# A change to a kernel

A Trainium2 kernel in raw Bass. Each change is traced through the code before it is run; then its result is given, and at the end why.

## The kernel

This version passes the check below. Parts that the changes do not touch are left out, as marked.

~~~python
from contextlib import ExitStack
import numpy as np
import concourse.bass as bass
from concourse import mybir
F32 = mybir.dt.float32
F32R = mybir.dt.float32r
BF16 = mybir.dt.bfloat16
U32 = mybir.dt.uint32
I32 = mybir.dt.int32
U8 = mybir.dt.uint8
ALU = mybir.AluOpType
ACT = mybir.ActivationFunctionType
AX = mybir.AxisListType
P = 128
B, S, D = 4, 1024, 256
NCTX, DCTX = 77, 192
H, DH = 4, 64
PR = H // 2
TPB = S // P
QT = 4
QW = QT * P
NKT = TPB + 1
NCP = NCTX + 1
NK = S + NCP
VW = DH + 1
VP = 3 * DH
NSC = 3
E, TOPK, G, TG, CAP = 64, 8, 8, 4, 256
EG = E // G
I = 128
ROUTE_SCALE = 2.5
NTOK = B * S
DUMP = CAP
ROW = D + 1 + E
LN_EPS = 1e-5
RMS_EPS = 1e-8
BIG = 1e30
MAGIC = 0x5F3759DF
SIDE = 3
RING = 8
PLANES = 3
JOIN_PARTS = 4
W_FREE = (16, 22, 39)
W_BUFS = W_FREE[-1]
NPR = 3
KEY_PAIRS = (NKT + 1) // 2
NORMED = {(B - 1, 0): ((0, 2), (2, 4)), (B - 1, 1): ((0, 2), (2, 3), (3, 4))}
CHOSEN = {(B - 1, 0): ((0, 2), (2, 4))}
BY_QUERIES = ((B - 1, 1),)
def key_order(b):
    return (0, 1, 2, 3, 4, 5, 6, 7, TPB) if b == 0 else (4, 5, 6, 7, 0, 1, 2, 3, TPB)
COST = {"z": {"act": 0.6}, "ln_turn": {"pe": 0.25, "act": 0.95}, "qk": {"pe": 1.75, "act": 1.2},
# ... lines 53 to 63 left out
SCORES, VALUES, COPIES = {"pe": 0.95, "act": 1.2}, {"pe": 1.75}, {"act": 2.4}
SLOT = 2.4
STATS_PIECES = 9
CHOICE = ("gates", "group_sums", "groups", "mask_groups", "bar_groups", "best", "replace", "chosen",
          "count", "pos", "slots", "slot_ids", "weights", "scale_weights")
CHOICE_TIME = {"gates": 0.9, "group_sums": 2.2, "groups": 0.85, "mask_groups": 1.4, "bar_groups": 0.45,
               "best": 0.75, "replace": 1.2, "chosen": 0.45, "count": 0.9, "pos": 0.9, "slots": 1.4, "slot_ids": 0.4,
               "weights": 1.2, "scale_weights": 0.65}
ENGINES = ("pe", "act", "dve", "pool", "sp")
UNITS = {"ln_turn": (1, "act"), "qk": (1, "act"), "v": (1, "act"), "q_turn": (1, "act"), "k_turn": (1, "act"),
         "max": (2, "dve"), "max_ctx": (2, "dve"), "qb": (2, "act"), "proj": (1, "dve"), "hn_turn": (1, "act"),
         "logits": (1, "act"), "pos": (1, "dve")}
PATIENCE = 0.3
FILLS = 5
HALF_SCATTERS = 16 * QT * TOPK
PHASE = 2 * NKT * PR
KEY_PACE = 4
ROOM = 1
LAST_MAXIMA = ((0, 12), (17, 29), (33, 50))
LAST_ROUTES = ((0, 0, 37), (0, 2, 43), (1, 0, 56))
ROUTE_PACE = 6
START = -60
class Plan:
# ... lines 87 to 89 left out
        order = [(b, x, pr) for b in range(B) for x in range(2) for pr in range(PR)]
# ... lines 91 to 144 left out
    def fill(self, g, cost):
        for e, c in cost.items():
            at = g
            while c > 0:
                have = self.load.get((e, at), 0.0)
                part = min(c, max(SLOT - have, 0.0))
                self.load[(e, at)] = have + part
                c -= part
                at += 1
    def put(self, t, first, after=(), room=ROOM):
        first = max([first, self.newest.get(t[0], first)] + [self.at[k] + hop for k, hop in after])
        cost = COST[t[0]]
        def over(g):
            return max([0.0] + [self.load.get((e, g), 0.0) + c - SLOT for e, c in cost.items()])
        g = min(range(first, first + room + 1), key=over)
        self.slots.setdefault(g, []).append(t)
        for e, c in cost.items():
            self.load[(e, g)] = self.load.get((e, g), 0.0) + c
        self.at[t] = self.newest[t[0]] = g
        return g
    def chain(self, tasks, first, after=(), pace=0):
        for n, t in enumerate(tasks):
            self.put(t, first + int(pace * n), after)
            after = [(t, 0 if n + 1 < len(tasks) and set(COST[tasks[n + 1][0]]) == set(COST[t[0]]) else 1)]
        return after
    def scales(self, blk, first):
        self.chain([("scale", *blk, q) for q in range(2)], first + 1, pace=2)
    def stats(self, b, first):
        self.put(("x_next", b), first, [(("z", b - 1, TPB), 1)])
        self.chain([("stats", b, n) for n in range(STATS_PIECES)], first, [(("x_next", b), 4)])
# ... lines 175 to 207 left out
        after = [(("neg", *self.last_blk), 1)] if first > 0 else []
# ... lines 209 to 215 left out
    def route(self, half, first):
# ... lines 217 to 226 left out
        pace = 1.0 if half < (B - 2, 1) and x else 0.5
        for n in range(QT * TOPK):
            self.last_scatter = first + int(pace * n)
            self.slots.setdefault(self.last_scatter, []).append(("scat", b, x, n // TOPK, n % TOPK))
    def add(self, kind, *args):
        if kind == "scores":
            self.steps.append(args)
            if args[3] == 0:
                self.blocks.append(args[:3])
        self.tasks.append((kind, *args))
    def row_tasks(self, b, x, q0, q1):
        out = [("proj", b, x, t) for t in range(q0, q1)]
        out += [("hn_scale", b, x, n, q0, q1) for n in range(4)]
        out += [("hn", b, x, t) for t in range(q0, q1)]
        for t in range(q0, q1):
            out.append(("hn_turn", b, x, t))
            if t > q0:
                out.append(("logits", b, x, t - 1))
        return out + [("logits", b, x, q1 - 1)]
    def choice_tasks(self, b, x, q0, q1):
        return [(kind, b, x, q0, q1) for kind in CHOICE] + [("scat", b, x, q, k) for q in range(q0, q1)
                                                             for k in range(TOPK)]
    def route_tasks(self, b, x):
        out = [t for tiles in NORMED.get((b, x), ((0, QT),)) for t in self.row_tasks(b, x, *tiles)]
        last = out.index(("hn", b, x, QT - 1))
        out[last + 1:last + 1] = [("store", b, x), ("residual", b, 1) if x == 0 else ("residual", b + 1, 0)]
        for part in CHOSEN.get((b, x), ((0, QT),)):
            out += [(kind, b, x, *part) for kind in CHOICE]
        return out
    def normed_with(self, b, x, q):
        return next(k for k in NORMED.get((b, x), ((0, QT),)) if k[0] <= q < k[1])
    def needs(self, t):
        kind = t[0]
        def made(b, j, each=NKT, of=1):
            return each * b + key_order(b).index(j) // of
        def tile_at(at):
            return at // NKT, key_order(at // NKT)[at % NKT]
        if kind in ("z", "ln_turn", "qk", "v", "q_turn", "k_turn"):
            b, j = t[1:]
            at, pair = made(b, j), made(b, j, KEY_PAIRS, 2)
            two_before = tile_at(at - 2) if at >= 2 else None
            mine = key_order(b).index(j) // 2
        if kind == "z":
# ... lines 270 to 373 left out
        elif kind == "hn":
            b, x, q = t[1:]
            yield "act", 0.42, [("hn_scale", b, x, 3, *self.normed_with(b, x, q), "dve")] + (
                [("scat", b - 1, x, QT - 1, TOPK - 1, "pool", 3.5)] if b else [])
        elif kind == "hn_turn":
            n = self.rank[t]
# ... lines 380 to 386 left out
        elif kind in CHOICE:
# ... lines 388 to 398 left out
            if kind == "slot_ids" and b and not q0:
                done.append(("scat", b - 1, x, QT - 1, TOPK - 1, "pool", 3.5))
            yield "dve", CHOICE_TIME[kind] * (0.36 + 0.16 * (q1 - q0)), done
        elif kind == "scat":
# ... lines 403 to 443 left out
    def behind(self, t, e):
        if t == ("residual", 0, 0) and e == "pool":
            return [("qb", 0, 0, 0, "act")]
        if t == ("stats", 1, 0):
            return [("neg", 0, 0, 0, "dve")]
        if e == "pe" and t[0] == "max" and t[1:4] == (0, 0, 0) and t[5] == 0:
            return [("ln_turn", 0, TPB, "pe")]
        if e == "pe" and t[0] in ("max", "max_ctx") and t[1:4] == (0, 0, 1):
            return [("qb", 0, 0, 0, "pe")]
        return []
    def paced(self, b, x, q, k):
        if (b, x) < (B - 2, 0):
            return NKT * PR * (2 * b + x + 2) + (TOPK * q + k) // 2
    def normed(self, at):
        b, pair = at // KEY_PAIRS, at % KEY_PAIRS
        return ("norm_q" if pair < KEY_PAIRS - 1 else "norm", b, pair, "pool")
    def schedule(self):
# ... lines 461 to 482 left out
        self.order = {e: [] for e in ENGINES}
        banks = [None] * SIDE
        filled = 0
        self.units = []
        def ready(e, n, t, time, done):
            at = free[e]
            for k in done:
# ... lines 490 to 492 left out
                if k not in end:
                    return None
                at = max(at, end[k] + late)
            if e == "pe" and t[0] in UNITS:
                for i in range(UNITS[t[0]][0]):
                    last = banks[(filled + i) % SIDE]
                    if last:
                        if last not in end:
                            return None
                        at = max(at, end[last] + 0.06)
            return at
        best = {}
        while any(queues[e] for e in ENGINES):
            for e in ENGINES:
                if e in best:
                    continue
                can = [(ready(e, *k[-1]), k[-1]) for k in queues[e].values()]
                can = [k for k in can if k[0] is not None]
                if can:
                    soon = min(k[0] for k in can)
                    best[e] = min((k for k in can if k[0] <= soon + PATIENCE), key=lambda k: k[1][0])
            e = min(best, key=lambda k: best[k][0])
            at, (n, t, time, done) = best[e]
            queues[e][t[0]].pop()
            if not queues[e][t[0]]:
                del queues[e][t[0]]
            free[e] = end[(*t, e)] = at + time
            self.order[e].append(t)
            if e == "pe" and t[0] in UNITS:
                count, by = UNITS[t[0]]
                for i in range(count):
                    banks[filled % SIDE] = (*t, by)
                    filled += 1
                self.units += [t] if count == 1 else [(*t, i) for i in range(count)]
            best = {}
        self.end = end
def build(nc, a, out):
    with ExitStack() as ctx:
        def sem(name):
            return ctx.enter_context(nc.semaphore(name))
        slot_rows = nc.dram_tensor("slot_rows", [E * CAP, ROW], F32).ap()
        sums = [nc.dram_tensor(f"sum{n}", [NTOK + DUMP, D], F32).ap() for n in range(1, PLANES)]
        names = ["x_loaded", "ctx_loaded", "wqkv_in", "wkvx_in", "qk_g_in", "misc_in", "mask_loaded", "mask_made", "ctx_masked",
                 "const_made", "empty_made", "pads_made", "filled", "vec_step", "pool_step", "stats_done", "z_made", "unit_full",
                 "emptied_act", "emptied_vec", "squares_summed", "rs_made", "normed", "hi_made", "lo_made", "ql_made",
                 "kb_copied0", "kb_copied1", "neg_made", "scores_full", "probs_made", "values_done",
                 "o_copied", "o_scaled", "xres_loaded", "xres_based", "x2_stored", "hn_scaled", "hn_made", "sel_made",
                 "slots_made", "rows_made", "scattered0", "scattered1",
                 *[f"w_early{n}" for n in range(3)], *[f"w_loaded{n}" for n in range(W_BUFS)],
                 *[f"x_in{n}" for n in range(RING)], "rows_turned", "turned_copied", "gate_up", "silu_made", "h_made",
                 "y_full", "y_made", *[f"added{n}" for n in range(PLANES)], *[f"sums{n}_in" for n in range(JOIN_PARTS)],
                 *[f"out{n}_in" for n in range(JOIN_PARTS)], "summed", "stored_out"]
        program(nc, a, out, slot_rows, sums, {n: sem(n) for n in names}, ctx)
def rsqrt(v, link, x, shifted, y, t, pieces=range(4)):
    if 0 in pieces:
        link(v.tensor_scalar(shifted, x.bitcast(U32), 1, None, ALU.logical_shift_right))
        link(v.tensor_scalar(y.bitcast(I32), shifted, -1.0, float(MAGIC), ALU.mult, ALU.add))
    for n in pieces:
        if n > 0:
            link(v.scalar_tensor_tensor(t, y, -0.5, y, ALU.mult, ALU.mult))
            link(v.tensor_tensor(t, t, x, ALU.mult))
            link(v.scalar_tensor_tensor(y, t, 1.5, y, ALU.add, ALU.mult))
def layernorm_stats(v, link, s, m, b, piece):
    eps_v, scale, scale2, half, shifted = (m[n] for n in ("st_v", "ln_s", "st_r", "st_t", "st_i"))
    mean, var = m["mv"][:, :, 0], m["mv"][:, :, 1]
    lat = slice(0, TPB)
    if piece < 3:
# ... lines 560 to 572 left out
    elif piece == 4:
        link(v.tensor_scalar(eps_v[:], var, LN_EPS, None, ALU.add))
        rsqrt(v, link, eps_v[:], shifted[:], scale[:], half[:], (0, 1))
    elif piece == 5:
        rsqrt(v, link, eps_v[:], shifted[:], scale[:], half[:], (2, 3))
    elif piece == 6:
        link(v.tensor_tensor(eps_v[:, lat], scale[:, lat], scale[:, lat], ALU.mult))
        link(v.tensor_tensor(eps_v[:, lat], eps_v[:, lat], var[:, lat], ALU.mult))
        link(v.tensor_scalar(eps_v[:, lat], eps_v[:, lat], LN_EPS, None, ALU.add))
        rsqrt(v, link, eps_v[:, lat], shifted[:, lat], scale2[:, lat], half[:, lat], (0,))
    elif piece == 7:
        rsqrt(v, link, eps_v[:, lat], shifted[:, lat], scale2[:, lat], half[:, lat], (1, 2))
    else:
        rsqrt(v, link, eps_v[:, lat], shifted[:, lat], scale2[:, lat], half[:, lat], (3,))
        link(v.tensor_tensor(scale[:, lat], scale[:, lat], scale2[:, lat], ALU.mult))
        v.scalar_tensor_tensor(m["ln_nb"][:], mean, -1.0, scale[:], ALU.mult, ALU.mult).then_inc(s["stats_done"], 1)
def program(nc, a, out, slot_rows, sums, s, ctx):
    def sb(name, shape, dt=F32):
        return ctx.enter_context(nc.sbuf_tensor(name, shape, dt))
    with ExitStack() as first:
        def sb_first(name, shape, dt=F32):
            return first.enter_context(nc.sbuf_tensor(name, shape, dt))
        pool_mem = sb_first("pool", [P, PR * NKT * VP + TPB * D + 4 * 2 * D])
        K = [sb_first("K0", [P, H, NK], F32R), sb_first("K1", [P, H, NK], F32R)]
# ... lines 597 to 602 left out
        xres = sb_first("xres", [P, QT, D])
        sq = sb_first("sq", [P, 2, 2 * H, DH])
        st = sb_first("st", [P, 2, 2, H, 2 * DH], F32R)
        Kb = sb_first("Kb", [VW, H, NK], F32R)
        qbT = [sb_first("qbT0", [VW, 2, QW], F32R), sb_first("qbT1", [VW, 2, QW], F32R)]
        wqkv = sb_first("wqkv_s", [P, 2, 3 * D])
        wkvx = sb_first("wkvx_s", [DCTX // 2, 2, 2 * D])
        rows = [sb_first("rows0", [P, QT, ROW]), sb_first("rows1", [P, QT, ROW])]
        reused = (pool_mem, *K, Q0, *Q1, QL0, *QL1, V1, probs, oT, xres, sq, st, Kb, *qbT, wqkv, wkvx, *rows)
        sizes = [int(np.prod(k.shape[1:])) for k in reused]
    (pool_2, K0_2, K1_2, Q0_2, Q1a_2, Q1b_2, QL0_2, QL1a_2, QL1b_2, V1_2, probs_2, oT_2, xres_2, sq_2, st_2,
     Kb_2, qbT0_2, qbT1_2, wqkv_2, wkvx_2, rows0_2, rows1_2) = (
        sb(f"again{n}", [P, size]) for n, size in enumerate(sizes))
    wo = sb("wo_s", [P, PR, D])
    gate = sb("gate_s", [P, 2, E])
    gate_bias = sb("gate_bias_s", [P, E])
    bo = sb("bo_s", [P, D])
    ln_g, ln_b = sb("ln_g_s", [P, 2]), sb("ln_b_s", [P, 2])
    lx_g, lx_b = sb("lx_g_s", [DCTX // 2, 2]), sb("lx_b_s", [DCTX // 2, 2])
    qk_g = sb("qk_g_s", [P, 2 * DH])
    gam = sb("gam", [P, H, DH])
    ident = sb("ident", [P, P])
    tri = sb("tri", [P, P], BF16)
    ones = sb("ones_b", [P, P], BF16)
    slot_base = sb("slot_base", [P, E])
    token_id = sb("token_id", [P, TPB])
    x_at, raw_at = PR * NKT * VP, PR * NKT * VP + TPB * D
    V = [pool_mem[:, 0:x_at].rearrange("p (g t d) -> p g t d", g=PR, t=NKT), V1[:]]
    den = sb("den", [P, QW])
    xin = pool_mem[:, x_at:raw_at].rearrange("p (t d) -> p t d", t=TPB)
    xctx = sb("xctx", [NCTX, DCTX])
    mask_u8 = sb("mask_u8", [NCTX, B], U8)
    mask_bias = sb("mask_bias", [NCTX, B])
    kept, masked = sb("kept", [P, B, NCP], U8), sb("masked", [P, B, NCP], U8)
    ctx_first = sb("ctx_first", [P, H, NCP])
    bn = sb("bn", [P, NKT, 6])
    mv = sb("mv", [P, NKT, 2])
    st_v, st_t, st_r = (sb(n, [P, NKT]) for n in ("st_v", "st_t", "st_r"))
    st_i = sb("st_i", [P, NKT], U32)
    ln_s, ln_nb = sb("ln_s", [P, NKT]), sb("ln_nb", [P, NKT])
    z = sb("z", [P, 2, D])
    lnT = sb("lnT", [P, 2, 2, P])
    raw = pool_mem[:, raw_at:].rearrange("p (s c a h d) -> p s c a h d", s=2, c=2, a=2, h=H)
    rs_v, rs_y, rs_t = (sb(n, [P, 2, 2, 2, H]) for n in ("rs_v", "rs_y", "rs_t"))
    rs_i = sb("rs_i", [P, 2, 2, 2, H], U32)
    mp = sb("mp", [P, 2, QT, 3])
    mx = sb("mx", [P, 2, QT])
    bnC, mvC = sb("bnC", [P, QT, 6]), sb("mvC", [P, QT, 2])
    c_v, c_y, c_t, c_nb = (sb(n, [P, QT]) for n in ("c_v", "c_y", "c_t", "c_nb"))
    c_i = sb("c_i", [P, QT], U32)
    hnT = sb("hnT", [P, 2, 2, P])
    sc, sfc, rep, sel, wsel = (sb(n, [P, QT, E]) for n in ("sc", "sfc", "rep", "sel", "wsel"))
    th, key = sb("th", [P, QT, E]), wsel
# ... lines 656 to 658 left out
    gs, pen = (sb(n, [P, QT, G]) for n in ("gs", "pen"))
    gm8, v8, k8, adj = (sb(n, [P, QT, 8]) for n in ("gm8", "v8", "k8", "adj"))
    g4, gr = sb("g4", [P, QT, 8]), sb("gr", [P, QT, 8])
    selb = sb("selb", [P, QT, E], BF16)
    carry = sb("carry", [P, QT + 1, E], BF16)
    wden = sb("wden", [P, QT])
    slot_idx = [sb("slot_idx0", [P, QT, 8], U32), sb("slot_idx1", [P, QT, 8], U32)]
    ps_s = ctx.enter_context(nc.psum_tensor("ps_s", [P, NSC, QW], F32))
    ps_o = ctx.enter_context(nc.psum_tensor("ps_o", [P, 2, QW], F32))
    ps_u = ctx.enter_context(nc.psum_tensor("ps_u", [P, SIDE, 512], F32))
    m = locals()
    def parts(t, count, size):
        return [t[:, size * n:size * (n + 1)] for n in range(count)]
    w_at = parts(pool_2, 8, 3 * D) + parts(K0_2, 5, 3 * D) + parts(Q1a_2, 2, 3 * D) + parts(QL1a_2, 1, 3 * D)
    w_at += parts(Q0_2, 2, 3 * D) + parts(QL0_2, 1, 3 * D) + parts(sq_2, 1, 3 * D) + parts(st_2, 2, 3 * D)
    w_at += parts(K1_2, 5, 3 * D) + parts(Kb_2, 5, 3 * D) + parts(probs_2, 4, 3 * D) + parts(Q1b_2, 2, 3 * D)
    w_at += parts(qbT1_2, 1, 3 * D)
    xr = parts(wqkv_2, 2, 2 * ROW) + parts(wkvx_2, 1, 2 * ROW) + parts(rows0_2, 2, 2 * ROW)
    xr += parts(rows1_2, 2, 2 * ROW) + parts(qbT0_2, 1, 2 * ROW)
    xr = [k.rearrange("p (t r) -> p t r", t=2) for k in xr]
    y_out = [k.rearrange("p (t d) -> p t d", t=2) for k in parts(V1_2, 6, 2 * D) + parts(oT_2, 2, 2 * D)]
    xT = [k.rearrange("p (c q) -> p c q", c=2) for k in parts(QL1b_2, 2, 2 * CAP)]
    silu, hid = parts(xres_2, 4, CAP)[0:2], parts(xres_2, 4, CAP)[2:4]
    size = NTOK // P // JOIN_PARTS * D
    sum_at = [parts(K1_2, 2, size) + parts(Q0_2, 1, size) + parts(Q1a_2, 1, size),
              parts(pool_2, 3, size) + parts(Kb_2, 1, size), parts(K0_2, 2, size) + parts(Kb_2, 2, size)[1:]
              + parts(Q1b_2, 1, size)]
    row_ids = sb("row_ids", [P, RING, 2], U32)
    ps_x, ps_g, ps_y = (k.rearrange("p b (t q) -> p b t q", t=2) for k in (ps_s[:, 0:2], ps_u[:, 0:2], ps_o[:, 0:2]))
    slots_dram = slot_rows.rearrange("(e p t) r -> e p t r", p=P, t=2)
    plan = Plan()
    units, steps, blocks = plan.units, plan.steps, plan.blocks
    unit_no = {u: i for i, u in enumerate(units)}
    step_no = {u: i for i, u in enumerate(steps)}
    block_no = {u: i for i, u in enumerate(blocks)}
    logit_units = [u for u in units if u[0] == "logits"]
    turn_units = [u for u in units if u[0] == "hn_turn"]
    pos_units = [u for u in units if u[0] == "pos"]
    scaled_no = {(t[4], *t[1:3]): n for n, t in enumerate(t for t in plan.tasks if t[0] == "hn_scale" and t[3] == 3)}
    part_no = {(*u[1:3], q): n for n, u in enumerate(pos_units) for q in range(u[3], u[4])}
    def owner(u):
        return "vec" if UNITS[u[0]][1] == "dve" else "act"
    emptied = [0] * len(units)
    for e in ("act", "dve"):
        n = 0
        for t in plan.order[e]:
            if t[0] in UNITS and UNITS[t[0]][1] == e:
                for u in [t] if UNITS[t[0]][0] == 1 else [(*t, i) for i in range(2)]:
                    n += 1
                    emptied[unit_no[u]] = n
    def bank(u):
        return ps_u[:, unit_no[u] % SIDE, :]
    def wait_full(eng, u):
        eng.wait_ge(s["unit_full"], unit_no[u] + 1)
    def wait_empty(eng, u):
        eng.wait_ge(s["emptied_" + owner(u)], emptied[unit_no[u]])
    def wait_block(eng, blk):
        eng.wait_ge(s["values_done"], NKT * (block_no[blk] + 1))
    def rows_of(j):
        return P if j < TPB else NCTX
    def queries(b, x):
        return (Q0, QL0) if x == 0 else (Q1[b % 2], QL1[b % 2])
    quarters = st[:].rearrange("p c a (g e) d -> p (c a g) (e d)", e=2).rearrange("p k (f d) -> p k f d", f=4)
    def of_block(b, x, n, k):
        return (k // 2, 2 * n + k % 2) if (b, x) in BY_QUERIES else (n, k)
    def raw_pairs(at):
        return raw[:, at % 2].rearrange("p c a (g e) d -> p (c a g) e d", e=2)
    def made(b, j, each=NKT, of=1):
        return each * b + key_order(b).index(j) // of
    def of_tiles(pair):
        return slice(0, 4 * PR) if pair < KEY_PAIRS - 1 else slice(2 * PR, 3 * PR)
    def ql_count(at):
        return (KEY_PAIRS - 1) * (at // KEY_PAIRS) + min(at % KEY_PAIRS + 1, KEY_PAIRS - 1)
    def keys_of(pair):
        return slice(2 * PR, of_tiles(pair).stop)
    def norms(r, at, pair):
        flat = r[:, at % 2].rearrange("p c a h -> p (c a h)")
        return flat if pair < KEY_PAIRS - 1 else flat[:, 2 * H:3 * H]
    x_dram = a["x"].rearrange("(b t p) d -> b p t d", b=B, p=P)
    out_dram = out[0:NTOK, :].rearrange("(b t p) d -> b p t d", b=B, p=P)
    empty = rows[0][:, 0:2, :]
    with ExitStack() as inner, nc.Block() as block:
        inner.enter_context(nc.allow_non_contiguous_dma(reason="small constants"))
        @block.sync
        def _(sp):
            def fill_slots(half):
                mine = slice(half * E // 2, (half + 1) * E // 2)
                sp.dma_start(slot_rows.rearrange("(e p t) r -> p e (t r)", p=P, t=2)[:, mine, :],
                             empty.rearrange("p t r -> p (t r)").unsqueeze(1).to_broadcast([P, E // 2, 2 * ROW])
                             ).then_inc(s["filled"], 16)
            def copy_kb(b, pr):
                for h in range(2 * pr, 2 * pr + 2):
                    high = slice(0, DH) if h % 2 == 0 else slice(DH, 2 * DH)
                    sp.dma_start(Kb[0:DH, h, 0:NK].bitcast(F32), K[b % 2][high, h, :].bitcast(F32)
                                 ).then_inc(s[f"kb_copied{pr}"], 16)
            sp.dma_start(xin, x_dram[0]).then_inc(s["x_loaded"], 16)
            sp.dma_start(xctx[:], a["ctx"][0]).then_inc(s["ctx_loaded"], 16)
            for dst, src in ((ln_g, a["ln_g"]), (ln_b, a["ln_b"]), (wqkv, a["wqkv"])):
                sp.dma_start(dst[:], src).then_inc(s["wqkv_in"], 16)
            sp.dma_start(qk_g[:], a["qk_g"].to_broadcast([P, 2 * DH])).then_inc(s["qk_g_in"], 16)
            for dst, src in ((lx_g, a["lx_g"]), (lx_b, a["lx_b"]), (wkvx, a["wkvx"])):
                sp.dma_start(dst[:], src).then_inc(s["wkvx_in"], 16)
            sp.dma_start(mask_u8[:], a["mask_col"].rearrange("b n o -> n (b o)")).then_inc(s["mask_loaded"], 16)
            sp.dma_start(kept[:, :, 0:NCTX], a["mask_row"].rearrange("b o n -> o b n").to_broadcast([P, B, NCTX])
                         ).then_inc(s["mask_loaded"], 16)
            sp.dma_start(bo[:], a["bo"].to_broadcast([P, D])).then_inc(s["misc_in"], 16)
            sp.dma_start(gate_bias[:], a["gate_bias"].to_broadcast([P, E])).then_inc(s["misc_in"], 16)
            sp.dma_start(wo[:], a["wo"]).then_inc(s["misc_in"], 16)
            sp.dma_start(gate[:], a["gate"]).then_inc(s["misc_in"], 16)
            sp.wait_ge(s["empty_made"], 1)
            fill_slots(0)
            for t in plan.order["sp"]:
                kind = t[0]
                if kind == "kv_done":
# ... lines 773 to 778 left out
                    if b == 0:
                        copy_kb(0, 1)
                        fill_slots(1)
                        sp.dma_start(out[NTOK:NTOK + DUMP, :].rearrange("(p t) d -> p t d", t=2),
                                     rows[1][:, 0:2, 0:D]).then_inc(s["filled"], 16)
                        for plane in sums:
                            sp.dma_start(plane.rearrange("(p t) d -> p t d", p=P),
                                         rows[1][:, 0:1, 0:D].to_broadcast([P, (NTOK + DUMP) // P, D])
                                         ).then_inc(s["filled"], 16)
                elif kind == "o_copy" and t[2:] == (1, 1):
# ... lines 789 to 822 left out
            def load_rows(e):
                sp.dma_start(xr[e % RING], slots_dram[e]).then_inc(s[f"x_in{e % RING}"], 16)
            for x in range(2):
                sp.wait_ge(s[f"scattered{x}"], B * HALF_SCATTERS)
            sp.wait_ge(s["x2_stored"], 16 * 2 * B)
            for e in range(RING):
# ... lines 829 to 846 left out
        @block.gpsimd
        def _(pool):
            n_pool = 0
            def link(ins):
                nonlocal n_pool
                n_pool += 1
                ins.then_inc(s["pool_step"], 1)
                pool.wait_ge(s["pool_step"], n_pool)
            link(pool.memset(ident[:], 0.0))
            pool.affine_select(out=ident[:], in_=ident[:], compare_op=ALU.not_equal, fill=1.0, base=0,
                               pattern=[[-1, P]], channel_multiplier=1).then_inc(s["const_made"], 1)
            pool.memset(rows[1][:], 0.0)
            link(pool.memset(empty, 0.0))
            pool.iota(empty[:, :, D:D + 1], pattern=[[P, 2], [0, 1]], base=NTOK, channel_multiplier=1,
                      allow_small_or_imprecise_dtypes=True).then_inc(s["empty_made"], 1)
            pool.wait_ge(s["empty_made"], 1)
            link(pool.memset(Kb[DH:VW, :, :].bitcast(F32), 1.0))
            link(pool.memset(K[1][:, :, NK - 1:NK].bitcast(F32), 0.0))
            pool.memset(K[0][:, :, NK - 1:NK].bitcast(F32), 0.0).then_inc(s["pads_made"], 1)
            for v_ in V:
                pool.memset(v_[:, :, :, DH:2 * DH], 1.0).then_inc(s["pads_made"], 1)
            link(pool.memset(ones[:], 1.0))
            pool.affine_select(out=tri[:], in_=ones[:], compare_op=ALU.is_gt, fill=0.0, base=0, pattern=[[1, P]],
                               channel_multiplier=-1)
            pool.iota(slot_base[:], pattern=[[CAP, E]], base=1, channel_multiplier=0,
                      allow_small_or_imprecise_dtypes=True)
            pool.iota(token_id[:], pattern=[[P, TPB]], base=0, channel_multiplier=1,
                      allow_small_or_imprecise_dtypes=True).then_inc(s["const_made"], 1)
            def scatter(b, x, q, k):
                n = part_no[(b, x, q)]
                if k == 0:
                    pool.wait_ge(s["slots_made"], n + 1)
                    pool.wait_ge(s["rows_made"], n + 1)
                    pool.wait_ge(s["hn_made"], QT * (2 * b + x) + q + 1)
                    pool.wait_ge(s["filled"], 16 * FILLS)
                if plan.paced(b, x, q, k) and k % 2 == 0:
                    pool.wait_ge(s["values_done"], plan.paced(b, x, q, k) + 1)
                pool.indirect_dma_start(
                    out=slot_rows, out_offset=bass.IndirectOffsetOnAxis(ap=slot_idx[x][:, q, k:k + 1], axis=0),
                    in_=rows[x][:, q, :], in_offset=None, bounds_check=E * CAP - 1,
                    oob_is_err=False).then_inc(s[f"scattered{x}"], 16)
            for t in plan.order["pool"]:
                kind = t[0]
                if kind == "norm":
                    b, pair = t[1:]
                    at = KEY_PAIRS * b + pair
                    rows_ = raw[:, at % 2].rearrange("p c a h d -> p (c a h) d")
                    if pair == KEY_PAIRS - 1:
                        rows_ = rows_[:, 2 * H:3 * H, :]
                    y = norms(rs_y, at, pair)
                    pool.wait_ge(s["rs_made"], at + 1)
                    i = pool.tensor_tensor(rows_, rows_, y.unsqueeze(2).to_broadcast([P, y.shape[1], DH]), ALU.mult)
                    if pair == KEY_PAIRS - 1:
                        i.then_inc(s["normed"], 1)
                    else:
                        link(i)
                elif kind == "norm_q":
                    b, pair = t[1:]
                    at = KEY_PAIRS * b + pair
                    mine = raw[:, at % 2, 0].rearrange("p a h d -> p a (h d)")
                    if at == 0:
                        pool.wait_ge(s["pads_made"], 2)
                    pool.tensor_tensor(mine, mine, gam[:].rearrange("p h d -> p (h d)").unsqueeze(1).to_broadcast(
                        [P, 2, H * DH]), ALU.mult).then_inc(s["normed"], 1)
                elif kind == "lo":
                    b, pair = t[1:]
                    at = KEY_PAIRS * b + pair
# ... lines 914 to 942 left out
            for e in range(E):
# ... lines 944 to 946 left out
                for t in range(2):
                    pool.indirect_dma_start(
                        out=(out, *sums)[e % PLANES],
                        out_offset=bass.IndirectOffsetOnAxis(ap=row_ids[:, e % RING, t:t + 1], axis=0),
                        in_=y_out[e % RING][:, t, :], in_offset=None, bounds_check=NTOK + DUMP - 1, oob_is_err=True,
                        compute_op=ALU.add).then_inc(s[f"added{e % PLANES}"], 16)
        @block.tensor
        def _(pe):
            def free_bank(u):
                if unit_no[u] >= SIDE:
                    wait_empty(pe, units[unit_no[u] - SIDE])
            pe.wait_ge(s["const_made"], 1)
            for t in plan.order["pe"]:
# ... lines 960 to 1002 left out
                elif kind == "max":
# ... lines 1004 to 1008 left out
                    for i in range(2):
                        free_bank((*t, i))
                        pe.matmul(bank((*t, i))[:, :], queries(b, x)[0][:, 2 * pr + i, tile * P:(tile + 1) * P],
                                  K[b % 2][:, 2 * pr + i, half * 512:(half + 1) * 512], start=True, stop=True
                                  ).then_inc(s["unit_full"], 1)
                elif kind == "max_ctx":
# ... lines 1015 to 1019 left out
                    for k in range(QT):
                        pr, tile = of_block(b, x, n, k)
                        for i in range(2):
                            part = slice(DH * i, DH * (i + 1))
                            ins = pe.matmul(bank((*t, i))[:, k * NCP:(k + 1) * NCP],
                                            queries(b, x)[0][part, 2 * pr + i, tile * P:(tile + 1) * P],
                                            K[b % 2][part, 2 * pr + i, S:NK], start=(k == 0), stop=(k == QT - 1),
                                            skip_group_check=True)
                            if k == QT - 1:
                                ins.then_inc(s["unit_full"], 1)
# ... lines 1030 to 1040 left out
                elif kind == "scores":
# ... lines 1042 to 1050 left out
                    for hh in range(2):
# ... lines 1052 to 1055 left out
                        if (b, x) in BY_QUERIES:
                            for e in range(2):
                                h, mine = 2 * hh + e, slice(2 * P * e, 2 * P * (e + 1))
                                pe.matmul(dst[:, mine], K[b % 2][:, h, kt * P:kt * P + rk],
                                          queries(b, x)[0][:, h, 2 * P * pr:2 * P * (pr + 1)], start=(e == 0),
                                          stop=False, skip_group_check=True)
                                i = pe.matmul(dst[:, mine], Kb[:, h, kt * P:kt * P + rk],
                                              qbT[block_no[(b, x, pr)] % 2][:, hh, mine], start=False, stop=(e == 1),
                                              skip_group_check=True)
                            i.then_inc(s["scores_full"], 1)
                            continue
                        pe.matmul(dst, K[b % 2][:, h, kt * P:kt * P + rk], queries(b, x)[0][:, h, :], start=True,
                                  stop=False)
                        pe.matmul(dst, Kb[:, h, kt * P:kt * P + rk], qbT[block_no[(b, x, pr)] % 2][:, hh, :],
                                  start=False, stop=True).then_inc(s["scores_full"], 1)
                elif kind == "values":
                    b, x, pr, kt = t[1:]
# ... lines 1073 to 1079 left out
                    for hh in range(2):
                        pe.wait_ge(s["probs_made"], 2 * n + hh + 1)
                        if (b, x) in BY_QUERIES:
                            for e in range(2):
                                mine = slice(2 * P * e, 2 * P * (e + 1))
                                i = pe.matmul(ps_o[:, e, 2 * P * hh:2 * P * (hh + 1)],
                                              V[b % 2][0:rk, hh, kt, DH * e:DH * e + P], probs[0:rk, n % NPR, hh, mine],
                                              start=(kt == 0 and hh == 0), stop=(kt == NKT - 1 and hh == 1),
                                              skip_group_check=True)
                            continue
                        i = pe.matmul(ps_o[:, hh, :], V[b % 2][0:rk, pr, kt, DH * hh:DH * hh + P],
# ... lines 1091 to 1104 left out
                elif kind == "hn_turn":
                    b, x, tile = t[1:]
                    pe.wait_ge(s["hn_made"], QT * (2 * b + x) + tile + 1)
                    for c in range(2):
                        i = pe.transpose(bank(t)[:, c * P:(c + 1) * P], rows[x][:, tile, c * P:(c + 1) * P], ident[:])
                    i.then_inc(s["unit_full"], 1)
                elif kind == "logits":
# ... lines 1112 to 1117 left out
                elif kind == "pos":
# ... lines 1119 to 1123 left out
                    for tile in range(first, end):
                        dst = bank(t)[:, tile * E:(tile + 1) * E]
                        pe.matmul(dst, tri[:], selb[:, tile, :], start=(tile == first), stop=False,
                                  skip_group_check=True)
                        i = pe.matmul(dst, ones[:], carry[:, tile, :], start=False, stop=(tile == end - 1),
                                      skip_group_check=True)
                    i.then_inc(s["unit_full"], 1)
            def turn(e):
                pe.wait_ge(s[f"x_in{e % RING}"], 16 * (e // RING + 1))
                if e >= 2:
                    pe.wait_ge(s["turned_copied"], e - 1)
                for k in range(2):
                    for t in range(2):
                        i = pe.transpose(ps_x[:, e % 2, k, t * P:(t + 1) * P], xr[e % RING][:, t, k * P:(k + 1) * P],
                                         ident[:])
                i.then_inc(s["rows_turned"], 1)
# ... lines 1140 to 1154 left out
            def down(e):
                pe.wait_ge(s["h_made"], e + 1)
                if e >= 2:
                    pe.wait_ge(s["y_made"], e - 1)
                for t in range(2):
                    i = pe.matmul(ps_y[:, e % 2, t, :], hid[e % 2][:, t * P:(t + 1) * P],
                                  w_at[e % W_BUFS][:, 4 * I:4 * I + D], start=True, stop=True)
                i.then_inc(s["y_full"], 1)
            turn(0)
# ... lines 1164 to 1172 left out
        def _(act):
            for t in plan.order["act"]:
# ... lines 1175 to 1295 left out
                elif kind == "hn":
# ... lines 1297 to 1299 left out
                    if tile == 0:
                        if b == 0:
                            act.wait_ge(s["filled"], 16 * FILLS)
                        else:
                            act.wait_ge(s[f"scattered{x}"], HALF_SCATTERS * b)
                    act.activation(rows[x][:, tile, 0:D], xres[:, tile, :], ACT.Identity,
                                   scale=c_y[:, tile:tile + 1], bias=c_nb[:, tile:tile + 1]).then_inc(s["hn_made"], 1)
                elif kind == "hn_turn":
# ... lines 1308 to 1318 left out
            def copy(e):
                act.wait_ge(s["rows_turned"], e + 1)
                if e >= 2:
                    act.wait_ge(s["gate_up"], e - 1)
                act.activation(xT[e % 2], ps_x[:, e % 2, :, :], ACT.Copy).then_inc(s["turned_copied"], 1)
            def gate_of(e):
                act.wait_ge(s["gate_up"], e + 1)
                if e >= 2:
                    act.wait_ge(s["h_made"], e - 1)
                act.activation(silu[e % 2], ps_g[:, e % 2, 0, :], ACT.Silu).then_inc(s["silu_made"], 1)
# ... lines 1329 to 1336 left out
        def _(v):
            n_vec = 0
            def link(ins):
                nonlocal n_vec
                n_vec += 1
                ins.then_inc(s["vec_step"], 1)
                v.wait_ge(s["vec_step"], n_vec)
# ... lines 1344 to 1349 left out
            for h in range(H):
                i = v.scalar_tensor_tensor(gam[:, h, :], qk_g[:, 0:DH], DH ** -0.5, qk_g[:, DH:2 * DH], ALU.mult,
                                           ALU.mult)
            i.then_inc(s["pads_made"], 1)
            v.wait_ge(s["mask_loaded"], 32)
            v.tensor_scalar(mask_bias[:], mask_u8[:], BIG, -BIG, ALU.mult, ALU.add)
            link(v.memset(kept[:, :, NCTX:NCP], 0))
            v.tensor_scalar(masked[:], kept[:], 0.0, None, ALU.is_equal).then_inc(s["mask_made"], 1)
            n_part = 0
            for t in plan.order["dve"]:
# ... lines 1360 to 1378 left out
                elif kind == "rs":
# ... lines 1380 to 1382 left out
                    if piece == 0:
                        v.wait_ge(s["squares_summed"], NKT * b + min(2 * pair + 2, NKT))
                        if at >= 2:
                            v.wait_ge(s["normed"], at - 1)
                        link(v.tensor_scalar(r, r, 1.0 / DH, RMS_EPS ** 2, ALU.mult, ALU.max))
                    rsqrt(v, link, r, shifted, y, half, (piece,))
                    if piece == 3:
# ... lines 1390 to 1396 left out
                elif kind == "mask_ctx":
# ... lines 1398 to 1405 left out
                    link(v.tensor_tensor(ctx_first[:], first_key.to_broadcast(by_head),
                                         masked[:, b, :].unsqueeze(1).to_broadcast(by_head), ALU.mult))
                    link(v.tensor_tensor(ctx_keys, ctx_keys.bitcast(F32), kept[:, b, :].unsqueeze(1).to_broadcast(by_head),
                                         ALU.mult))
                    v.tensor_tensor(ctx_keys, ctx_keys.bitcast(F32), ctx_first[:], ALU.add).then_inc(s["ctx_masked"], 1)
                elif kind == "max_ctx":
# ... lines 1412 to 1415 left out
                elif kind == "neg":
# ... lines 1417 to 1420 left out
                    if (b, x) in BY_QUERIES:
                        i = v.tensor_scalar(queries(b, x)[1][:, :, 2 * pr:2 * pr + 2, DH].rearrange(
                            "p (g i) t -> p g i t", i=2), mx[:].rearrange("p i (g t) -> p g i t", g=PR), -1.0, None, ALU.mult)
                    else:
                        i = v.tensor_scalar(queries(b, x)[1][:, 2 * pr:2 * pr + 2, :, DH:VW], mx[:].unsqueeze(3), -1.0,
                                            None, ALU.mult)
                    i.then_inc(s["neg_made"], 1)
                elif kind == "scale":
# ... lines 1429 to 1437 left out
                    link(v.reciprocal(sums_, sums_))
                    v.tensor_tensor(out_, out_, sums_, ALU.mult).then_inc(s["o_scaled"], 1)
                elif kind == "proj":
                    b, x, tile = t[1:]
# ... lines 1442 to 1447 left out
                elif kind == "hn_scale":
                    b, x, piece, q0, q1 = t[1:]
                    mine = slice(q0, q1)
                    if piece == 0:
                        if 2 * b + x and q0 == 0:
                            v.wait_ge(s["hn_made"], QT * (2 * b + x))
                        link(v.tensor_scalar(c_v[:, mine], mvC[:, mine, 1], LN_EPS, None, ALU.add))
                    rsqrt(v, link, c_v[:, mine], c_i[:, mine], c_y[:, mine], c_t[:, mine], (piece,))
                    if piece == 3:
                        v.scalar_tensor_tensor(c_nb[:, mine], mvC[:, mine, 0], -1.0, c_y[:, mine], ALU.mult, ALU.mult
                                               ).then_inc(s["hn_scaled"], 1)
                elif kind == "gates":
                    n_part += 1
                    wait_empty(v, ("logits", b, x, tiles.stop - 1))
                    link(v.tensor_scalar(sc_, th[:, tiles, :], 1.0, 0.5, ALU.add, ALU.mult))
                    link(v.tensor_tensor(sfc_, sc_, gate_bias[:].unsqueeze(1).to_broadcast([P, n_tiles, E]), ALU.add))
                elif kind == "group_sums":
# ... lines 1465 to 1483 left out
                elif kind == "mask_groups":
# ... lines 1485 to 1488 left out
                    link(v.tensor_tensor(pen[:, tiles, :], gr[:, tiles, :], gs[:, tiles, :], ALU.not_equal))
                    link(v.tensor_scalar(pen[:, tiles, :], pen[:, tiles, :], 2 * BIG, -BIG, ALU.mult, ALU.add))
                elif kind == "bar_groups":
                    by_group = sfc_.rearrange("p q (g e) -> p q g e", g=G)
# ... lines 1493 to 1503 left out
                    link(v.tensor_tensor(selb[:, tiles, :], rep_, sfc_, ALU.not_equal))
                elif kind == "count":
                    for q in range(*t[3:]):
                        i = v.tensor_tensor(carry[:, q + 1, :], carry[:, q, :], selb[:, q, :], ALU.add)
                        if q < tiles.stop - 1:
                            link(i)
                    i.then_inc(s["sel_made"], 1)
                elif kind == "pos":
                    if n_part == 1:
                        v.wait_ge(s["const_made"], 2)
                    pos = bank(t).rearrange("p (q e) -> p q e", e=E)[:, tiles, :]
                    link(v.tensor_tensor(key_, pos, slot_base[:].unsqueeze(1).to_broadcast([P, n_tiles, E]), ALU.add))
                    v.scalar_tensor_tensor(rep_, pos, float(CAP), selb[:, tiles, :], ALU.is_lt, ALU.mult
                                           ).then_inc(s["emptied_vec"], 1)
                elif kind == "slots":
                    wait_empty(v, ("pos", *t[1:]))
                    v.wait_ge(s["sel_made"], n_part)
                    if tiles.stop == QT:
                        link(v.tensor_copy(carry[:, 0, :], carry[:, QT, :]))
                    link(v.tensor_tensor(key_, key_, rep_, ALU.mult))
                    for q in range(*t[3:]):
                        i = v.max(k8[:, q, :], key[:, q, :])
                    link(i)
                elif kind == "slot_ids":
                    if b and tiles.start == 0:
                        v.wait_ge(s[f"scattered{x}"], HALF_SCATTERS * b)
                    link(v.tensor_scalar(adj[:, tiles, :], k8[:, tiles, :], 0.0, 1e6, ALU.is_equal, ALU.mult))
                    v.scalar_tensor_tensor(slot_idx[x][:, tiles, :], k8[:, tiles, :], -1.0, adj[:, tiles, :], ALU.add,
                                           ALU.add).then_inc(s["slots_made"], 1)
                elif kind == "weights":
                    link(v.tensor_tensor(wsel_, sc_, selb[:, tiles, :], ALU.mult))
                    link(v.tensor_reduce(wden_, wsel_, AX.X, ALU.add))
                    link(v.tensor_scalar(wden_, wden_, 1e-20, None, ALU.add))
                    link(v.reciprocal(wden_, wden_))
                elif kind == "scale_weights":
                    link(v.scalar_tensor_tensor(rows[x][:, tiles, D + 1:ROW], wsel_, ROUTE_SCALE,
                                                wden_.unsqueeze(2).to_broadcast([P, n_tiles, E]), ALU.mult, ALU.mult))
                    ids = slice(QT * x + tiles.start, QT * x + tiles.stop)
                    v.tensor_copy(rows[x][:, tiles, D:D + 1], token_id[:, ids].unsqueeze(2)).then_inc(s["rows_made"], 1)
                    if x == 1 and tiles.stop == QT:
                        v.wait_ge(s["rows_made"], n_part)
                        link(v.tensor_scalar(token_id[:], token_id[:], float(S), None, ALU.add))
            def hidden(e):
                v.wait_ge(s["silu_made"], e + 1)
                if e >= 2:
                    v.wait_ge(s["y_full"], e - 1)
                v.tensor_tensor(hid[e % 2], silu[e % 2], ps_g[:, e % 2, 1, :], ALU.mult).then_inc(s["h_made"], 1)
            def weigh(e):
                r = e % RING
                v.wait_ge(s["y_full"], e + 1)
                if e >= RING:
                    v.wait_ge(s[f"added{(e - RING) % PLANES}"], 32 * ((e - RING) // PLANES + 1))
                for t in range(2):
                    v.tensor_scalar(y_out[r][:, t, :], ps_y[:, e % 2, t, :], xr[r][:, t, D + 1 + e:D + 2 + e], None, ALU.mult)
                v.tensor_copy(row_ids[:, r, :].unsqueeze(2), xr[r][:, :, D:D + 1]).then_inc(s["y_made"], 1)
            hidden(0)
# ... lines 1560 to 1570 left out
def kernel(x, ctx_768, mask_BxS2_bk0, L0_xattn_ln_x_g, L0_xattn_ln_x_b, L0_xattn_ln_l_g, L0_xattn_ln_l_b,
# ... lines 1572 to 1574 left out
    from concourse.bass_utils import run_bass_kernel_spmd
    def chunks(wt, rows):
        return wt.reshape(-1, rows, wt.shape[-1]).transpose(1, 0, 2)
    arr = np.asarray
    mask = arr(mask_BxS2_bk0)
# ... lines 1580 to 1598 left out
    }
    nc = bacc.Bacc("TRN2", target_bir_lowering=False, num_devices=1, dynamic_dma_scratch_size=4096)
    arrays, aps = {}, {}
    for name, value in data.items():
        arrays[f"in_{name}"] = np.ascontiguousarray(value)
        aps[name] = nc.dram_tensor(f"in_{name}", value.shape, mybir.dt.from_np(value.dtype),
                                   kind="ExternalInput").ap()
    out = nc.dram_tensor("out_rows", (NTOK + DUMP, D), F32, kind="ExternalOutput").ap()
    build(nc, aps, out)
# ... lines 1608 to 1610 left out
~~~

## The check

Each version is built for the chip and then run in the instruction-level simulator with its race detector on. The run must end, and the outputs must be finite and agree with the reference within bounds. A version can fail by a data race, a semaphore race, a deadlock, NaN or inf, wrong values, a read of memory that it has not written, or a refusal by the build. The simulator fills memory that was never written with NaN and refuses most reads of bytes that still belong to an earlier tile.

## Change 1, to the kernel above

~~~diff
--- before.py
+++ after.py
@@ -530,7 +530,7 @@
     with ExitStack() as ctx:
         def sem(name):
             return ctx.enter_context(nc.semaphore(name))
-        slot_rows = nc.dram_tensor("slot_rows", [E * CAP, ROW], F32).ap()
+        slot_rows = nc.dram_tensor("slot_rows", [E * CAP + P, ROW], F32).ap()
         sums = [nc.dram_tensor(f"sum{n}", [NTOK + DUMP, D], F32).ap() for n in range(1, PLANES)]
         names = ["x_loaded", "ctx_loaded", "wqkv_in", "wkvx_in", "qk_g_in", "misc_in", "mask_loaded", "mask_made", "ctx_masked",
                  "const_made", "empty_made", "pads_made", "filled", "vec_step", "pool_step", "stats_done", "z_made", "unit_full",
@@ -626,6 +626,7 @@
     ones = sb("ones_b", [P, P], BF16)
     slot_base = sb("slot_base", [P, E])
     token_id = sb("token_id", [P, TPB])
+    spare_row = sb("spare_row", [P, 1])
     x_at, raw_at = PR * NKT * VP, PR * NKT * VP + TPB * D
     V = [pool_mem[:, 0:x_at].rearrange("p (g t d) -> p g t d", g=PR, t=NKT), V1[:]]
     den = sb("den", [P, QW])
@@ -685,7 +686,7 @@
               + parts(Q1b_2, 1, size)]
     row_ids = sb("row_ids", [P, RING, 2], U32)
     ps_x, ps_g, ps_y = (k.rearrange("p b (t q) -> p b t q", t=2) for k in (ps_s[:, 0:2], ps_u[:, 0:2], ps_o[:, 0:2]))
-    slots_dram = slot_rows.rearrange("(e p t) r -> e p t r", p=P, t=2)
+    slots_dram = slot_rows[0:E * CAP, :].rearrange("(e p t) r -> e p t r", p=P, t=2)
     plan = Plan()
     units, steps, blocks = plan.units, plan.steps, plan.blocks
     unit_no = {u: i for i, u in enumerate(units)}
@@ -743,7 +744,7 @@
         def _(sp):
             def fill_slots(half):
                 mine = slice(half * E // 2, (half + 1) * E // 2)
-                sp.dma_start(slot_rows.rearrange("(e p t) r -> p e (t r)", p=P, t=2)[:, mine, :],
+                sp.dma_start(slot_rows[0:E * CAP, :].rearrange("(e p t) r -> p e (t r)", p=P, t=2)[:, mine, :],
                              empty.rearrange("p t r -> p (t r)").unsqueeze(1).to_broadcast([P, E // 2, 2 * ROW])
                              ).then_inc(s["filled"], 16)
             def copy_kb(b, pr):
@@ -870,6 +871,8 @@
                                channel_multiplier=-1)
             pool.iota(slot_base[:], pattern=[[CAP, E]], base=1, channel_multiplier=0,
                       allow_small_or_imprecise_dtypes=True)
+            pool.iota(spare_row[:], pattern=[[0, 1]], base=E * CAP + 1, channel_multiplier=1,
+                      allow_small_or_imprecise_dtypes=True)
             pool.iota(token_id[:], pattern=[[P, TPB]], base=0, channel_multiplier=1,
                       allow_small_or_imprecise_dtypes=True).then_inc(s["const_made"], 1)
             def scatter(b, x, q, k):
@@ -883,8 +886,7 @@
                     pool.wait_ge(s["values_done"], plan.paced(b, x, q, k) + 1)
                 pool.indirect_dma_start(
                     out=slot_rows, out_offset=bass.IndirectOffsetOnAxis(ap=slot_idx[x][:, q, k:k + 1], axis=0),
-                    in_=rows[x][:, q, :], in_offset=None, bounds_check=E * CAP - 1,
-                    oob_is_err=False).then_inc(s[f"scattered{x}"], 16)
+                    in_=rows[x][:, q, :], in_offset=None).then_inc(s[f"scattered{x}"], 16)
             for t in plan.order["pool"]:
                 kind = t[0]
                 if kind == "norm":
@@ -1527,7 +1529,7 @@
                 elif kind == "slot_ids":
                     if b and tiles.start == 0:
                         v.wait_ge(s[f"scattered{x}"], HALF_SCATTERS * b)
-                    link(v.tensor_scalar(adj[:, tiles, :], k8[:, tiles, :], 0.0, 1e6, ALU.is_equal, ALU.mult))
+                    link(v.tensor_scalar(adj[:, tiles, :], k8[:, tiles, :], 0.0, spare_row[:], ALU.is_equal, ALU.mult))
                     v.scalar_tensor_tensor(slot_idx[x][:, tiles, :], k8[:, tiles, :], -1.0, adj[:, tiles, :], ALU.add,
                                            ALU.add).then_inc(s["slots_made"], 1)
                 elif kind == "weights":
~~~

### Trace

1. The hunks in order.
   - `slot_rows` grows from E * CAP = 16384 rows to 16384 + 128 = 16512 rows of ROW = 321 floats.
   - A new SBUF tensor `spare_row` [128, 1] in F32 is declared.
   - `slots_dram`, which the expert loads use, is built from `slot_rows[0:E * CAP, :]`.
   - `fill_slots` writes through the same slice, and its two `filled` increments stay.
   - A Pool `iota` writes `spare_row` as 16385 + p, between the iotas of `slot_base` and `token_id`.
   - The scatter loses `bounds_check` and `oob_is_err=False`; it still increments `scattered{x}` by 16.
   - `slot_ids` takes `spare_row[:]` as second scalar in place of 1e6.

2. Are the new indices in range? For a kept entry, `slot_base` is 256e + 1 and `pos` is below 256, so the key runs from 1 to 16384. The new index is key + 0 - 1, from 0 to 16383. For a dropped entry, `rep_` is 0, so the key is 0 and `adj` is 1 * (16385 + p). The index is 0 - 1 + 16385 + p = 16384 + p, from 16384 at p = 0 to 16511 at p = 127. The enlarged tensor has exactly 16512 rows, so the last one fits without a bounds check. All values are far below 2^24 and exact in fp32. No access goes out of bounds.

3. Is `spare_row[:]` a legal operand? It is a [P, 1] per-partition fp32 scalar beside the immediate 0.0, and the Trainium skill's VectorE page allows either kind as a scalar operand. Input, scalar and output all start at partition 0, so no quadrant question arises.

4. Is `spare_row` written before it is read? Its iota carries no increment of its own; the next one, on `token_id`, ends with `.then_inc(s["const_made"], 1)`. The Trainium skill's GPSIMD page says that each core finishes its share of one instruction before starting the next, and that an instruction completes only when all eight cores are done. The `token_id` completion therefore covers the earlier iota. VectorE's first `pos` runs `v.wait_ge(s["const_made"], 2)` when `n_part == 1`. `const_made` gets one from `ident` and one from `token_id`, so 2 means both. `slot_ids` follows `pos` in `CHOICE`, with `slots` between them needing the result. That read is ordered.

5. Do the slices keep the shapes? `slot_rows[0:E * CAP, :]` has 16384 rows = 64 * 128 * 2, so both rearrangements give the same views as before. The spare rows are not filled, but `load_rows` reads only `slots_dram[e]` with e up to 63, ending at row 16383. No unwritten DRAM row reaches an expert. Values of the output do not depend on the spare rows.

6. Do the semaphore counts hold? Each half has HALF_SCATTERS = 16 * 4 * 8 = 512 per batch, from 32 scatters of 16. The number of scatters and their increment are unchanged, so `HALF_SCATTERS * b` and `B * HALF_SCATTERS` are met as before. No wait is added or removed.

7. How do scatters now meet in DRAM? Before, a dropped entry had index about 1e6, beyond `bounds_check=E * CAP - 1`, and wrote nothing. Kept entries have distinct slots, because `pos` counts each expert's tokens and `carry` passes the count on across tiles, halves and batches. So unordered scatters had disjoint destinations. Now every dropped entry of partition p goes to row 16384 + p, whatever its q, k, x or b.

8. Are there dropped entries at all? There are B * S * TOPK = 4096 * 8 = 32768 choices and E * CAP = 16384 slots. At least 16384 choices must be dropped, whatever the data. They fall on 128 spare rows, so on average at least 128 per row, spread over the 8 pairs (b, x). An average of at least 16 of the 32 scatters of a half hit the same row.

9. A trip by hand: take a late token at partition p and tile q with six experts kept. `v.max` sorts the keys downwards, so k8 is nonzero at k = 0..5 and zero at k = 6 and 7. The scatter with k = 6 writes `rows[x][p, q, :]` to row 16384 + p, and the scatter with k = 7 writes the same 321 floats to that same row. With all eight dropped, eight scatters write it; tile q + 1 then writes other contents to it.

10. Does anything order the two? In `scatter`, waits at k == 0 are on `slots_made`, `rows_made`, `hn_made` and `filled`. The even-k wait is on `values_done`, which PE raises. None is on `scattered{x}`. The waits on `scattered{x}` in `slot_ids` and `hn` stand at the start of the next batch's same half, so they order batch b against b - 1 for one x, not the scatters within a half. The Trainium skill's DMA page says that two DMAs through the same engine are not ordered in their writes, and that only a wait on the first one's completion semaphore orders them. Issue order on the Pool queue does not close this.

11. Does one scatter by itself repeat an index? Each scatter has one index per partition, and spare rows differ by p, so indices inside one DMA are unique. The clash is only between DMAs. The kernel's dump rows show the contrast: `empty` holds ids NTOK + 128t + p, so the two unordered adds of an unfilled expert's slots go to distinct dump rows.

12. Weighing. Operand legality, index range, initialisation, counts and values all close. The fault is the write-write overlap on rows 16384..16511 of `slot_rows` by scatters in flight together. Pigeonhole on 32768 choices against 16384 slots makes the overlap certain on any data. No reader consumes the rows, so wrong values are not expected. The remaining doubt is whether the detector follows the addresses of an indirect destination. The forecast is a DRAM data race between scatters.

Verdict before the run: it fails with a data race (chance of passing: 14 in 100).

### Result

The version failed with a data race.

~~~text
RaceCondition: Single-core race (core 0)
WRITE(slot_rows) without proper synchronization with prior op WRITE(slot_rows) that updates scattered1 to 256, but this WRITE only waited on scattered1 >= 0. Both are SDMA packets (numbered per (queue, engine) ring, over the whole run, in the order their producers registered them): prior is packet #47 on SWDGE queue 0 (qPoolDynamic) engine 8; current is packet #55 on SWDGE queue 0 (qPoolDynamic) engine 8: same ring (engine 8), but no packet from #47 up to (not including) #55 carries DMB or WB, and a bit on the later packet itself orders nothing before it. Remedy: DMB or WB on the earlier packe [cut]
Prior Instruction I-726 :  PL DMACopy out=[dt.float32@slot_rows_set:[[321, 16512], [1, 321]]] in=[dt.float32@rows1_set+321:[[1284, 128], [1, 321]], dt.uint32@slot_idx1_set+15:[[32, 128], [1, 1]], R[Pool_last_index_724]] queue=qPoolDynamic mode=Copy oob_is_err=True cce_op=AluOpType.bypass single_packet=False ant_dge_precooked=False  update:S[scattered1]+=16
Current Instruction I-763 :  PL DMACopy out=[dt.float32@slot_rows_set:[[321, 16512], [1, 321]]] in=[dt.float32@rows1_set+642:[[1284, 128], [1, 321]], dt.uint32@slot_idx1_set+23:[[32, 128], [1, 1]], R[Pool_last_index_761]] queue=qPoolDynamic mode=Copy oob_is_err=True cce_op=AluOpType.bypass single_packet=False ant_dge_precooked=False  update:S[scattered1]+=16
~~~

## Trying a fix

Step 10 found this fault. Prior I-726 reads `slot_idx1_set+15` (q = 1, k = 7); current I-763 reads `+23` (q = 2, k = 7). Both can write row 16384 + p; `scattered1 >= 0` orders nothing. Rows distinct per (x, q, k, p) avoid serialising scatters. The remedy is cut.

~~~diff
--- before.py
+++ after.py
@@ -531,5 +531,5 @@
         def sem(name):
             return ctx.enter_context(nc.semaphore(name))
-        slot_rows = nc.dram_tensor("slot_rows", [E * CAP + P, ROW], F32).ap()
+        slot_rows = nc.dram_tensor("slot_rows", [E * CAP + 2 * QT * TOPK * CAP, ROW], F32).ap()
         sums = [nc.dram_tensor(f"sum{n}", [NTOK + DUMP, D], F32).ap() for n in range(1, PLANES)]
         names = ["x_loaded", "ctx_loaded", "wqkv_in", "wkvx_in", "qk_g_in", "misc_in", "mask_loaded", "mask_made", "ctx_masked",
@@ -872,5 +872,5 @@
             pool.iota(slot_base[:], pattern=[[CAP, E]], base=1, channel_multiplier=0,
                       allow_small_or_imprecise_dtypes=True)
-            pool.iota(spare_row[:], pattern=[[0, 1]], base=E * CAP + 1, channel_multiplier=1,
+            pool.iota(spare_row[:], pattern=[[0, 1]], base=E * CAP, channel_multiplier=1,
                       allow_small_or_imprecise_dtypes=True)
             pool.iota(token_id[:], pattern=[[P, TPB]], base=0, channel_multiplier=1,
@@ -1530,5 +1530,8 @@
                     if b and tiles.start == 0:
                         v.wait_ge(s[f"scattered{x}"], HALF_SCATTERS * b)
-                    link(v.tensor_scalar(adj[:, tiles, :], k8[:, tiles, :], 0.0, spare_row[:], ALU.is_equal, ALU.mult))
+                    spare = slot_base[:].rearrange("p (q k) -> p q k", k=TOPK)[:, QT * x + tiles.start:QT * x + tiles.stop, :]
+                    link(v.tensor_scalar(adj[:, tiles, :], spare, spare_row[:], None, ALU.add))
+                    link(v.scalar_tensor_tensor(adj[:, tiles, :], k8[:, tiles, :], 0.0, adj[:, tiles, :], ALU.is_equal,
+                                                ALU.mult))
                     v.scalar_tensor_tensor(slot_idx[x][:, tiles, :], k8[:, tiles, :], -1.0, adj[:, tiles, :], ALU.add,
                                            ALU.add).then_inc(s["slots_made"], 1)
~~~

With n = 32x + 8q + k, `slot_base` supplies 256n + 1, so a dropped entry gets row 16384 + 256n + p, at most 32639 of 32768. The `slot_ids` wait on `scattered{x}` orders reuse by the next batch. SBUF does not grow, and `link` counts its own new step. The remaining risks are the larger DRAM tensor and a clash elsewhere that the first race hid; both look small. Chance of passing: 88 in 100.

The patched version passed the check.

The run confirms that a spare row per (x, q, k, p) clears the race; the patched version was not run on a chip. The patch cures the fault: scatters stay unordered within a half, with no wait added between them and no bounds check; the one new wait is the `vec_step` wait in `link`. It gives up DRAM, since the stride of 256 leaves half of the 16384 spare rows unused, and adds one VectorE step. The three hunks were tested only together.

## Why change 1 failed

The rule comes from the Trainium skill's DMA page and the message: writes of packets on one ring are not ordered by queue position, while a wait on the earlier DMA's full completion count orders them. In the passing kernel `1e6` with `bounds_check=E * CAP - 1` and `oob_is_err=False` kept dropped entries from writing at all.

On a chip (not run) only unread rows would be mixed, since `slots_dram` covers rows 0 to 16383, so only the checker objects.

The trace in hindsight. Step 10 decided it, and steps 7 to 9 supplied the shared row. Step 12's doubt whether the detector follows indirect destinations is settled: the run failed while the scatters shared spare rows, and the patched version, whose scatters are as unordered within a half, passed with distinct rows.

Step 8's "whatever the data" assumes eight choices per token, which rests on partly left-out selection lines. "which PE raises" in step 10 rests on the left-out increment of `values_done`. Step 9's example, k = 6 and 7 of one tile, differs from the printed pair, k = 7 of tiles 1 and 2, but the mechanism is the same.

To carry over. When dropped entries of an indirect scatter stop being skipped by a bounds check and are sent to a spare row, check that no two scatters that can be in flight together share that row, since queue order does not order their writes.
